# A change to a kernel

A Trainium2 kernel in raw Bass for eight cores. Each change is traced through the code before it is run; then its result is given, and at the end why.

## The inputs

From the reference program:

~~~python
kernel_name = 'mk_recurrent_d1_jaxref_4096_0382c7'
def setup_inputs(seed: int = 0):
    np.random.seed(seed)
    _w = jnp.asarray
    def _L0_attn_setup():
        import math
        import jax, jax.numpy as jnp
        import numpy as np
        NUM_HEADS = 32
        NUM_KV_HEADS = 8
        HEAD_DIM = 128
        ROPE_THETA = 10000.0
        def rotate_half(x):
            x1, x2 = jnp.split(x, 2, axis=-1)
            return jnp.concatenate((-x2, x1), axis=-1)
        def rope_cos_sin(seq_len, dim, dtype):
            pos = jnp.arange(seq_len, dtype=jnp.float32)[:, None]
            freqs = jnp.exp(-jnp.arange(0, dim, 2, dtype=jnp.float32) * (math.log(ROPE_THETA) / dim))
            ang = pos * freqs
            cos = jnp.concatenate([jnp.cos(ang), jnp.cos(ang)], axis=-1)
            sin = jnp.concatenate([jnp.sin(ang), jnp.sin(ang)], axis=-1)
            return (cos[:, None, :].astype(dtype), sin[:, None, :].astype(dtype))
        key = jax.random.key(seed)
        k1, k2, k3, k4, k5 = jax.random.split(key, 5)
        B, S, Hd = (1, 2048, 4096)
        kv_dim = NUM_KV_HEADS * HEAD_DIM
        s = 0.02
        return {'hidden_states': jax.random.normal(k1, (B, S, Hd), jnp.float32), 'Wq': jax.random.normal(k2, (Hd, Hd), jnp.float32) * s, 'Wk': jax.random.normal(k3, (kv_dim, Hd), jnp.float32) * s, 'Wv': jax.random.normal(k4, (kv_dim, Hd), jnp.float32) * s, 'Wo': jax.random.normal(k5, (Hd, Hd), jnp.float32) * s}
    _L0_attn_in = _L0_attn_setup()
    def _L0_ffn_setup():
        import jax, jax.numpy as jnp
        import numpy as np
        LORA_R = 16
        SCALE = 16.0 / np.sqrt(16.0)
        NUM_EXPERTS = 4
        TOP_K = 2
        IN_F = 4096
        OUT_F = 4096
        key = jax.random.key(seed)
        k_x, k_a, k_b, k_r = jax.random.split(key, 4)
        x = jax.random.normal(k_x, (2, 2048, IN_F), dtype=jnp.float32)
        A = jax.random.normal(k_a, (NUM_EXPERTS, LORA_R, IN_F), dtype=jnp.float32) * (1.0 / np.sqrt(IN_F))
        B = jax.random.normal(k_b, (NUM_EXPERTS, OUT_F, LORA_R), dtype=jnp.float32) * 0.02
        Wr = jax.random.normal(k_r, (NUM_EXPERTS, IN_F), dtype=jnp.float32) * 0.02
        return {'x': x, 'A': A, 'B': B, 'Wr': Wr}
    _L0_ffn_in = _L0_ffn_setup()
    _d = {
        "L0_attn_hidden_states": _L0_attn_in["hidden_states"],
        "L0_attn_Wq": _L0_attn_in["Wq"],
        "L0_attn_Wk": _L0_attn_in["Wk"],
        "L0_attn_Wv": _L0_attn_in["Wv"],
        "L0_attn_Wo": _L0_attn_in["Wo"],
        "L0_ffn_A": _L0_ffn_in["A"],
        "L0_ffn_B": _L0_ffn_in["B"],
        "L0_ffn_Wr": _L0_ffn_in["Wr"],
    }
    _x0 = _d["L0_attn_hidden_states"]
    _d["L0_attn_hidden_states"] = jax.random.normal(jax.random.fold_in(jax.random.key(seed), 1), (8, 2048, 4096), dtype=_x0.dtype)
    del _x0
    return _d
~~~

## The kernel

This version passes the check below. Parts that the changes do not touch are left out, as marked.

~~~python
import math
from contextlib import ExitStack
import numpy as np
import concourse.bass as bass
import concourse.mybir as mybir
from concourse.bass_utils import run_bass_kernel_spmd
F32 = mybir.dt.float32
BF16 = mybir.dt.bfloat16
AF = mybir.ActivationFunctionType
ALU = mybir.AluOpType
AX = mybir.AxisListType
S = 2048
H = 4096
NHB = H // 128
NQH = 32
NKV = 8
TC = 512
NC = S // TC
NOB = NQH + 2 * NKV
INV_H = 1.0 / H
ISD = 1.0 / math.sqrt(128.0)
OBS = [("K", 0, 0), ("V", 0, 0)]
for _g in range(NKV):
    OBS += [("Q", _g, 0), ("Q", _g, 1)]
    if _g + 1 < NKV:
        OBS += [("K", _g + 1, 0), ("Q", _g, 2), ("V", _g + 1, 0), ("Q", _g, 3)]
    else:
        OBS += [("Q", _g, 2), ("Q", _g, 3)]
PU = [(o, c) for c in range(NC) for o in (0, 1)] + [(o, c) for o in range(2, NOB) for c in range(NC)]
NPU = len(PU)
LAST_PU = {o: p for p, (o, c) in enumerate(PU)}
PU_OF = {(OBS[o], c): p for p, (o, c) in enumerate(PU)}
NSLOT = 4 * NPU
START = 2 * NC
def ob_block(ob):
    kind, g, n = ob
    return {"Q": 4 * g + n, "K": NQH + g, "V": NQH + NKV + g}[kind]
CHUNKS = []
for _h in range(NQH):
    for _i in range(16):
        if _i < 8:
            CHUNKS.append((_h, _i, 0, _i + 1, True))
        else:
            CHUNKS.append((_h, _i, 0, 8, False))
            CHUNKS.append((_h, _i, 1, _i + 1 - 8, True))
NCHK = len(CHUNKS)
HALVES = [(h, j, b) for h in range(NQH) for j in range(4) for b in range(1 if j < 2 else 2)]
HALF_OF = {x: n for n, x in enumerate(HALVES)}
UNITS = [(h, j) for h in range(NQH) for j in range(4)]
T_LAG = 3
EV_LAG = 4
FIRST_SLOT = 46
LAST_GROUP = 672
def slot_of(s):
    if s < LAST_GROUP:
        return FIRST_SLOT + s
    return FIRST_SLOT + LAST_GROUP + (2 * (s - LAST_GROUP)) // 3
STEPS = {}
for _s in range(NCHK + 8):
    STEPS.setdefault(slot_of(_s), []).append(_s)
LAST_CHUNK = {}
for _s, (_h, _i, _b, _n, _e) in enumerate(CHUNKS):
    LAST_CHUNK[(_h, _i // 4, _b)] = _s
    LAST_CHUNK[(_h, _i // 4)] = _s
PV_AT = {}
for _n, (_h, _j, _b) in enumerate(HALVES):
    PV_AT.setdefault(LAST_CHUNK[(_h, _j)] + EV_LAG + _b, []).append(_n)
OEV_AT = {}
for _u, (_h, _j) in enumerate(UNITS):
    OEV_AT.setdefault(LAST_CHUNK[(_h, _j)] + EV_LAG + (1 if _j < 2 else 2), []).append(_u)
OLOAD_AT = {}
for _c in range(NC):
    _u = min(u for s, us in OEV_AT.items() for u in us if slot_of(s) > 4 * (NPU - NC + _c + 1))
    OLOAD_AT.setdefault(_u, []).append(_c)
def on_scalar(s):
    return s % 2 == 1
MAX_CNT, MIN_CNT, EA_CNT, CMB_CNT = [], [], [], []
TEVD_CNT, TEVA_CNT = [], []
_mx = _mn = _ea = _cm = _td = _ta = 0
for _s, (_h, _i, _b, _n, _e) in enumerate(CHUNKS):
    _mx += 1
    _mn += _b
    _ea += _b
    if _e:
        _cm += 1 + _b
    if on_scalar(_s):
        _ta += 1
    else:
        _td += 1
    MAX_CNT.append(_mx)
    MIN_CNT.append(_mn)
    EA_CNT.append(_ea)
    CMB_CNT.append(_cm)
    TEVD_CNT.append(_td)
    TEVA_CNT.append(_ta)
ROPE_CNT, VT_CNT = [], []
_r = _v = 0
for _o, _c in PU:
    if OBS[_o][0] == "V":
        _v += 1
    else:
        _r += 1
    ROPE_CNT.append(_r)
    VT_CNT.append(_v)
NROPE, NVT = _r, _v
def build_nc():
    nc = bass.Bass("TRN2", target_bir_lowering=False)
    st = ExitStack()
    xC = nc.dram_tensor("xC", [NC, 128, NHB * TC], F32, kind="ExternalInput")
    xT = nc.dram_tensor("xT", [H, S], F32, kind="ExternalInput")
    Wblk = nc.dram_tensor("Wblk", [NOB, 128, 4096], F32, kind="ExternalInput")
    Wo_blk = nc.dram_tensor("Wo_blk", [32, 128, 4096], F32, kind="ExternalInput")
    aw_in = nc.dram_tensor("aw_blk", [128, NHB * 68], F32, kind="ExternalInput")
    bc_in = nc.dram_tensor("bcat", [64, 4096], F32, kind="ExternalInput")
    cn_in = nc.dram_tensor("consts", [128, 512], F32, kind="ExternalInput")
    cf_in = nc.dram_tensor("cf32", [128, 32], F32, kind="ExternalInput")
    tg_in = nc.dram_tensor("trig", [128, 4096], F32, kind="ExternalInput")
    outT = nc.dram_tensor("outT", [H, S], F32, kind="ExternalOutput")
    OTs = nc.dram_tensor("OTs", [NC, 128, NQH * TC], BF16, kind="Internal")
    M2s = nc.dram_tensor("M2s", [64, S], BF16, kind="Internal")
    def sem(name):
        return st.enter_context(nc.semaphore(name))
    def sb(ctx, name, shape, dt):
        return ctx.enter_context(nc.sbuf_tensor(name, shape, dt))
# ... lines 125 to 128 left out
    ident = const_sb[:, 0:128]
# ... lines 130 to 134 left out
    with ExitStack() as p1:
        trig = sb(p1, "trig_sb", [128, 2 * S], BF16)
        qraw = [sb(p1, f"qraw{i}", [128, TC], BF16) for i in range(2)]
        rot = sb(p1, "rot", [128, TC], BF16)
        kt0 = sb(p1, "kt0", [128, S], BF16)
        vt0 = sb(p1, "vt0", [128, 16, 128], BF16)
        negm = sb(p1, "negm", [128, 8], F32)
        shift = sb(p1, "shift", [128, 8], F32)
        den = sb(p1, "den", [128, 8], F32)
        ea = sb(p1, "ea", [128, 8], F32)
        dsum = sb(p1, "dsum", [128, 8], F32)
        rden = sb(p1, "rden", [128, 8], F32)
        with ExitStack() as p1b:
            kt1 = sb(p1b, "kt1", [128, S], BF16)
            vt1 = sb(p1b, "vt1", [128, 16, 128], BF16)
            qring = [sb(p1b, f"qring{i}", [128, TC], BF16) for i in range(8)]
            pr = [sb(p1b, f"pr{i}", [128, 1024], BF16) for i in range(4)]
            ptt = [sb(p1b, f"ptt{i}", [128, 8, TC], BF16) for i in range(2)]
            ost = [sb(p1b, f"ost{i}", [128, TC], BF16) for i in range(2)]
        with ExitStack() as p0:
            sq = [sb(p0, f"sq{i}", [128, 4096], BF16) for i in range(2)]
# ... lines 156 to 173 left out
    kt, vt = [kt0, kt1], [vt0, vt1]
# ... lines 175 to 180 left out
    def psums(*shapes):
        with ExitStack() as ps:
            return [ps.enter_context(nc.psum_tensor(n, s, d)) for n, s, d in shapes]
    pp0, pp1, ps0, ps1, p_pt, p_o = psums(
        ("pp0", [128, TC], F32), ("pp1", [128, TC], F32), ("ps0", [128, 1024], F32), ("ps1", [128, 1024], F32),
        ("p_pt", [128, 1024], BF16), ("p_o", [128, TC], F32))
    p_pr, p_s = [pp0, pp1], [ps0, ps1]
    _a, _b, sx0, sy0, sx1, sy1, p_g, p_aw = psums(
        ("pu0", [128, TC], F32), ("pu1", [128, TC], F32), ("sx0", [128, TC], F32), ("sy0", [128, TC], F32),
        ("sx1", [128, TC], F32), ("sy1", [128, TC], F32), ("p_g", [128, TC], F32), ("p_aw", [128, TC], F32))
# ... lines 191 to 205 left out
    s_proj, s_pev, s_rot, s_rope, s_vt, s_vev = (
        sem(n) for n in ("s_proj", "s_pev", "s_rot", "s_rope", "s_vt", "s_vev"))
    s_qk, s_max, s_min, s_exp, s_ea, s_sum2, s_rec, s_scale, s_t, s_tevd, s_teva, s_pv, s_oev = (
        sem(n) for n in ("s_qk", "s_max", "s_min", "s_exp", "s_ea", "s_sum2", "s_rec", "s_scale", "s_t", "s_tevd",
                         "s_teva", "s_pv", "s_oev"))
# ... lines 211 to 218 left out
    for t in range(4 * START, max(STEPS) + 1):
        if t in vt_at:
            pt_uses.append(("V", vt_at[t]))
        for s in STEPS.get(t, []):
            if 0 <= s - T_LAG < NCHK:
                pt_uses.append(("T", s - T_LAG))
    use_before = {u: (pt_uses[n - 1] if n else None) for n, u in enumerate(pt_uses)}
    def wait_transpose_bank(t, use):
        was = use_before[use]
        if was is None:
            return
        kind, k = was
        if kind == "V":
            t.wait_ge(s_vev, VT_CNT[k])
        elif on_scalar(k):
            t.wait_ge(s_teva, TEVA_CNT[k])
        else:
            t.wait_ge(s_tevd, TEVD_CNT[k])
    def pe_sums(t, c):
        if c >= 2:
            t.wait_ge(s_mv, 3 * (c - 1))
        for q in range(4):
            n = 4 * c + q
            t.wait_ge(s_sq, n + 1)
            for k in range(8):
                hb = 8 * q + k
                t.matmul(p_sx[c % 2][:], ones, xn[c][:, hb * TC:(hb + 1) * TC], start=(hb == 0), stop=(hb == NHB - 1))
                mm = t.matmul(p_sy[c % 2][:], ones, sq[n % 2][:, k * TC:(k + 1) * TC],
                              start=(hb == 0), stop=(hb == NHB - 1))
            mm.then_inc(s_sum, 1)
    def pe_quarter(t, p, k):
        o, c = PU[p]
        if k == 0:
            if c == 0:
                t.wait_ge(d_w[o % 2], 16 * (o // 2 + 1))
            if p < START and o == 0:
                t.wait_ge(s_xn, 8 * (c + 1))
            if p >= 2:
                t.wait_ge(s_pev, p - 1)
        for hb in range(8 * k, 8 * k + 8):
            mm = t.matmul(p_pr[p % 2][:], wg[o % 2][:, hb * 128:(hb + 1) * 128], xn[c][:, hb * TC:(hb + 1) * TC],
                          start=(hb == 0), stop=(hb == NHB - 1))
        if k == 3:
            mm.then_inc(s_proj, 1)
    def pe_transpose_v(t, p):
        t.wait_ge(s_pev, p + 1)
        wait_transpose_bank(t, ("V", p))
        for b in range(4):
            mm = t.transpose(p_pt[:, b * 128:(b + 1) * 128], qraw[p % 2][:, b * 128:(b + 1) * 128], ident)
        mm.then_inc(s_vt, 1)
    def pe_router(t, c):
        if c == 0:
            t.wait_ge(d_aw, 16)
        else:
            t.wait_ge(s_mid2, c)
        for hb in range(NHB):
            mm = t.matmul(p_aw[0:68, :], aw[:, hb * 68:(hb + 1) * 68], xn[c][:, hb * TC:(hb + 1) * TC],
                          start=(hb == 0), stop=(hb == NHB - 1))
        mm.then_inc(s_aw, 1)
    def pe_logits(t, c):
        t.wait_ge(s_lgt, c + 1)
        if c >= 1:
            t.wait_ge(s_vev, c)
        for b in range(4):
            mm = t.transpose(p_g[:, b * 4:(b + 1) * 4], lgt[0:4, b * 128:(b + 1) * 128], eye4)
        mm.then_inc(s_lgp, 1)
    def pe_gates(t, c):
        t.wait_ge(s_gch, 12 * (c + 1))
        for b in range(4):
            mm = t.matmul(p_g[0:64, b * 128:(b + 1) * 128], gx[:, b * 64:(b + 1) * 64], ident4, start=True, stop=True)
        mm.then_inc(s_gp, 1)
    def pe_start(t):
        t.wait_ge(d_const, 16)
        t.wait_ge(d_cf, 16)
        pe_sums(t, 0)
        pe_sums(t, 1)
        for c in range(NC):
            for k in range(4):
                pe_quarter(t, 2 * c, k)
            pe_router(t, c)
            pe_logits(t, c)
            for k in range(4):
                pe_quarter(t, 2 * c + 1, k)
            pe_gates(t, c)
            if c + 2 < NC:
                pe_sums(t, c + 2)
            t.wait_ge(s_g4, c + 1)
            pe_transpose_v(t, 2 * c + 1)
    def pe_scores(t, s):
        h, i, b, nb, end = CHUNKS[s]
        g, qi = h // 4, 4 * h + i // 4
        if s >= 2:
            t.wait_ge(s_exp, s - 1)
        if i % 4 == 0 and b == 0:
            t.wait_ge(s_rope, ROPE_CNT[PU_OF[(("Q", g, h % 4), i // 4)]])
        lhs = qring[qi % 8][:, (i % 4) * 128:(i % 4 + 1) * 128]
        n = nb * 128
        for x in range(0, n, 512):
            w = min(512, n - x)
            diag = end and x + w == n
            mm = t.matmul(p_s[s % 2][:, x:x + w], lhs, kt[g % 2][:, b * 1024 + x:b * 1024 + x + w],
                          start=True, stop=not diag)
            if diag:
                mm = t.matmul(p_s[s % 2][:, n - 128:n], ident, maskneg, start=False, stop=True)
        mm.then_inc(s_qk, 1)
    def pe_transpose(t, s):
        h, i, b, nb, end = CHUNKS[s]
        t.wait_ge(s_scale, s + 1)
        wait_transpose_bank(t, ("T", s))
        for k in range(nb):
            mm = t.transpose(p_pt[:, k * 128:(k + 1) * 128], pr[s % 4][:, k * 128:(k + 1) * 128], ident)
        mm.then_inc(s_t, 1)
    def pe_values(t, n):
        h, j, b = HALVES[n]
        g, u = h // 4, UNITS.index((h, j))
        last = LAST_CHUNK[(h, j, b)]
        before = last - 1 if j < 2 else last - 2
        for s in (before, last):
            if on_scalar(s):
                t.wait_ge(s_teva, TEVA_CNT[s])
            else:
                t.wait_ge(s_tevd, TEVD_CNT[s])
        if b == 0 and u >= 1:
            t.wait_ge(s_oev, u)
        if b == 0 and h % 4 == 0:
            t.wait_ge(s_vev, VT_CNT[PU_OF[(("V", g, 0), j)]])
        nkb = 4 * j + 4
        for kb in range(8 * b, min(nkb, 8 * b + 8)):
            v0 = max(0, kb - 4 * j) * 128
            mm = t.matmul(p_o[:, v0:TC], vt[g % 2][:, kb, :], ptt[n % 2][:, kb - 8 * b, v0:TC],
                          start=(kb == 0), stop=(kb == nkb - 1))
        mm.then_inc(s_pv, 1)
    def pe_output(t):
        t.wait_ge(s_oev, len(UNITS))
        t.wait_ge(s_exp, NCHK)
        t.wait_ge(d_bcat, 16)
        t.wait_ge(d_mids, 16)
        for nb in range(32):
            o = NOB + nb
            t.wait_ge(d_w[o % 2], 16 * (o // 2 + 1))
            for c in range(NC):
                k = 4 * nb + c
                if nb == 0:
                    t.wait_ge(d_o[2 * c], 16)
                    t.wait_ge(d_o[2 * c + 1], 16)
                if k >= 4:
                    t.wait_ge(s_mul, k - 3)
                t.matmul(p_dl[k % 4][:], bcat[0:64, nb * 128:(nb + 1) * 128], mids[0:64, c * TC:(c + 1) * TC],
                         start=True, stop=True).then_inc(s_dl, 1)
                for h in range(NQH):
                    mm = t.matmul(p_st[k % 4][:], wg[o % 2][:, h * 128:(h + 1) * 128], xn[c][:, h * TC:(h + 1) * TC],
                                  start=(h == 0), stop=(h == NQH - 1))
                mm.then_inc(s_st, 1)
    def pe_program(t):
        pe_start(t)
        for sl in range(4 * START, max(STEPS) + 1):
            if sl in vt_at:
                pe_transpose_v(t, vt_at[sl])
            if sl < NSLOT:
                pe_quarter(t, sl // 4, sl % 4)
            for s in STEPS.get(sl, []):
                if s < NCHK:
                    pe_scores(t, s)
                for n in PV_AT.get(s, []):
                    pe_values(t, n)
                if 0 <= s - T_LAG < NCHK:
                    pe_transpose(t, s - T_LAG)
        pe_output(t)
    def act_squares(a, c, quarters):
        for q in quarters:
            n = 4 * c + q
            a.wait_ge(d_x[n], 16)
            if n >= 2:
                a.wait_ge(s_sum, n - 1)
            a.activation(sq[n % 2][:], xn[c][:, 8 * q * TC:8 * (q + 1) * TC], AF.Square).then_inc(s_sq, 1)
    def act_rstd(a, c):
        a.wait_ge(s_mv, 3 * (c + 1))
        a.activation(lnv[:], var[:], AF.Ln, bias=EPS_c).then_inc(s_ln, 1)
        a.wait_ge(s_ln, c + 1)
        if c >= 2:
            a.wait_ge(s_xn, 8 * (c - 1))
        a.activation(rstd[c % 2][:], lnv[:], AF.Exp, scale=-0.5).then_inc(s_rstd, 1)
    def act_evict_projection(a, p):
        o, c = PU[p]
        a.wait_ge(s_proj, p + 1)
        if p >= 2:
            if OBS[PU[p - 2][0]][0] == "V":
                a.wait_ge(s_vt, VT_CNT[p - 2])
            else:
                a.wait_ge(s_rope, ROPE_CNT[p - 2])
        if OBS[o][0] == "Q":
            a.activation(qraw[p % 2][:], p_pr[p % 2][:], AF.Copy, scale=ISD).then_inc(s_pev, 1)
        else:
            a.copy(qraw[p % 2][:], p_pr[p % 2][:]).then_inc(s_pev, 1)
    def act_logits(a, c):
        a.wait_ge(s_aw, c + 1)
        if c >= 1:
            a.wait_ge(s_lgp, c)
        a.copy(lgt[0:4, :], p_aw[64:68, :]).then_inc(s_lgt, 1)
    def act_gate_exp(a, c):
        a.wait_ge(s_gch, 12 * c + 8)
        a.activation(dl[:], dl[:], AF.Exp).then_inc(s_gexp, 1)
    def act_gates(a, c):
        a.wait_ge(s_gp, c + 1)
        if c >= 1:
            a.wait_ge(s_mid2, c)
        a.copy(g4[:], p_g[0:64, :]).then_inc(s_g4, 1)
    def act_start(a):
        a.wait_ge(d_cf, 16)
# ... lines 428 to 430 left out
        act_rstd(a, 1)
        for c in range(NC):
            if c + 2 < NC:
                act_squares(a, c + 2, (0, 1))
            act_evict_projection(a, 2 * c)
# ... lines 436 to 438 left out
            act_gates(a, c)
            if c + 2 < NC:
                act_squares(a, c + 2, (2, 3))
                act_rstd(a, c + 2)
    def act_evict_transposed(a, s):
        h, i, b, nb, end = CHUNKS[s]
        n = HALF_OF[(h, i // 4, b)]
        a.wait_ge(s_t, s + 1)
        if n >= 2:
            a.wait_ge(s_pv, n - 1)
        r = i % 4
        a.copy(ptt[n % 2][:, 0:nb, r * 128:(r + 1) * 128], p_pt[:, 0:nb * 128]).then_inc(s_teva, 1)
    def act_exp(a, s):
        h, i, b, nb, end = CHUNKS[s]
        k = s % 8
        if b == 0:
            a.wait_ge(s_max, MAX_CNT[s])
            bias = negm[:, k:k + 1]
        else:
            a.wait_ge(s_min, MIN_CNT[s])
            bias = shift[:, k:k + 1]
        if s >= 4:
            a.wait_ge(s_t, s - 3)
        a.activation(pr[s % 4][:, 0:nb * 128], p_s[s % 2][:, 0:nb * 128], AF.Exp, bias=bias,
                     accum_out=den[:, k:k + 1]).then_inc(s_exp, 1)
        if b == 1:
            ka = (s - 1) % 8
            a.activation(ea[:, k:k + 1], negm[:, ka:ka + 1], AF.Exp, bias=bias, scale=-1.0).then_inc(s_ea, 1)
    def act_evict_o(a, u):
        h, j = UNITS[u]
        a.wait_ge(s_pv, HALF_OF[(h, j, 0 if j < 2 else 1)] + 1)
        if u >= 2:
            a.wait_ge(d_ost[u % 2], 16 * (u // 2))
        a.copy(ost[u % 2][:], p_o[:]).then_inc(s_oev, 1)
    def act_output(a):
        for k in range(128):
            a.wait_ge(s_dl, k + 1)
            if k >= 2:
                a.wait_ge(s_mul, k - 1)
            a.activation(gt3[k % 2][:], p_dl[k % 4][:], AF.Silu).then_inc(s_gate, 1)
    def act_program(a):
        act_start(a)
        for sl in range(4 * START, max(STEPS) + 1):
            if sl % 4 == 0 and START < sl // 4 <= NPU:
                act_evict_projection(a, sl // 4 - 1)
            for s in STEPS.get(sl, []):
                for u in OEV_AT.get(s, []):
                    act_evict_o(a, u)
                if 0 <= s - EV_LAG < NCHK and on_scalar(s - EV_LAG):
                    act_evict_transposed(a, s - EV_LAG)
                if s < NCHK:
                    act_exp(a, s)
        act_output(a)
    def dve_mean_var(v, c):
        v.wait_ge(s_sum, 4 * (c + 1))
        if c >= 1:
            v.wait_ge(s_ln, c)
        v.tensor_scalar(mean[:], p_sx[c % 2][:], INV_H, None, ALU.mult).then_inc(s_mv, 1)
        v.wait_ge(s_mv, 3 * c + 1)
        v.tensor_tensor(var[:], mean[:], mean[:], ALU.mult).then_inc(s_mv, 1)
        v.wait_ge(s_mv, 3 * c + 2)
        v.scalar_tensor_tensor(var[:], p_sy[c % 2][:], INV_H, var[:], ALU.mult, ALU.subtract).then_inc(s_mv, 1)
    def dve_normalise(v, c):
        v.wait_ge(s_rstd, c + 1)
        v.scalar_tensor_tensor(nmr[c % 2][:], mean[:], -1.0, rstd[c % 2][:], ALU.mult, ALU.mult).then_inc(s_nmr, 1)
        r_bc = bass.AP(rstd[c % 2], 0, [[TC, 128], [0, 4], [1, TC]])
        n_bc = bass.AP(nmr[c % 2], 0, [[TC, 128], [0, 4], [1, TC]])
        for q in range(8):
            x4 = bass.AP(xn[c], 4 * q * TC, [[NHB * TC, 128], [TC, 4], [1, TC]])
            v.tensor_tensor(x4, x4, r_bc, ALU.mult).then_inc(s_xm, 1)
            if q == 0:
                v.wait_ge(s_nmr, c + 1)
            v.wait_ge(s_xm, 8 * c + q + 1)
            v.tensor_tensor(x4, x4, n_bc, ALU.add).then_inc(s_xn, 1)
    def dve_rotate(v, p):
        o, c = PU[p]
        kind, g, n = OBS[o]
        r = ROPE_CNT[p] - 1
        cos = trig[:, c * TC:(c + 1) * TC]
        q = qraw[p % 2]
        v.wait_ge(s_pev, p + 1)
        if r >= 1:
            v.wait_ge(s_rope, r)
        v.tensor_tensor(rot[0:64, :], q[64:128, :], trig[64:128, S + c * TC:S + (c + 1) * TC], ALU.mult).then_inc(s_rot, 1)
        v.tensor_tensor(rot[64:128, :], q[0:64, :], trig[0:64, S + c * TC:S + (c + 1) * TC], ALU.mult).then_inc(s_rot, 1)
        v.wait_ge(s_rot, 3 * r + 2)
        v.tensor_tensor(q[:], q[:], cos, ALU.mult).then_inc(s_rot, 1)
        if kind == "Q":
            h = 4 * g + n
            dst = qring[(4 * h + c) % 8][:]
            if h >= 2:
                v.wait_ge(s_qk, LAST_CHUNK[(h - 2, c)] + 1)
        else:
            dst = kt[g % 2][:, c * TC:(c + 1) * TC]
            if g >= 2 and c == 0:
                v.wait_ge(s_qk, 96 * (g - 1))
        v.wait_ge(s_rot, 3 * r + 3)
        v.tensor_tensor(dst, q[:], rot[:], ALU.add).then_inc(s_rope, 1)
    def dve_evict_v(v, p):
        o, c = PU[p]
        g = OBS[o][1]
        v.wait_ge(s_vt, VT_CNT[p])
        if g >= 2 and c == 0:
            v.wait_ge(s_pv, 24 * (g - 1))
        v.tensor_copy(vt[g % 2][:, 4 * c:4 * c + 4, :], p_pt[:, 0:TC]).then_inc(s_vev, 1)
    def dve_router(v, c):
        n = 12 * c
        l_e = bass.AP(lg, 0, [[16, 128], [4, 4], [1, 4], [0, 4]])
        l_o = bass.AP(lg, 0, [[16, 128], [4, 4], [0, 4], [1, 4]])
        cmp4 = bass.AP(gcmp, 0, [[64, 128], [16, 4], [4, 4], [1, 4]])
        eq4 = bass.AP(geq, 0, [[64, 128], [16, 4], [4, 4], [1, 4]])
        tri4 = bass.AP(cf_sb, 8, [[32, 128], [0, 4], [1, 16]])
        eq3 = bass.AP(geq, 0, [[64, 128], [16, 4], [1, 16]])
        l3 = bass.AP(lg, 0, [[16, 128], [4, 4], [1, 4]])
        d3 = bass.AP(dl, 0, [[16, 128], [4, 4], [1, 4]])
        max_bc = bass.AP(gmax, 0, [[4, 128], [1, 4], [0, 4]])
        d_bc = bass.AP(dl, 0, [[16, 128], [1, 16], [0, 16]])
        rec_bc = bass.AP(grec, 0, [[4, 128], [1, 4], [0, 64]])
        gx3 = bass.AP(gx, 0, [[256, 128], [16, 16], [1, 16]])
        gx2 = bass.AP(gx, 0, [[256, 128], [64, 4], [1, 64]])
        v.wait_ge(s_lgp, c + 1)
        v.tensor_copy(lg[:], p_g[:, 0:16]).then_inc(s_gch, 1)
        v.wait_ge(s_gch, n + 1)
        v.tensor_tensor(cmp4, l_o, l_e, ALU.is_gt).then_inc(s_gch, 1)
        v.tensor_tensor(eq4, l_o, l_e, ALU.is_equal).then_inc(s_gch, 1)
        v.wait_ge(s_gch, n + 3)
        v.tensor_tensor(eq3, eq3, tri4, ALU.mult).then_inc(s_gch, 1)
        v.wait_ge(s_gch, n + 4)
        v.tensor_tensor(gcmp[:], gcmp[:], geq[:], ALU.add).then_inc(s_gch, 1)
        v.wait_ge(s_gch, n + 5)
        v.reduce_sum(rank[:], bass.AP(gcmp, 0, [[64, 128], [4, 16], [1, 4]]), AX.X).then_inc(s_gch, 1)
        v.reduce_max(gmax[:], l3, AX.X).then_inc(s_gch, 1)
        v.wait_ge(s_gch, n + 7)
        v.tensor_tensor(d3, l3, max_bc, ALU.subtract).then_inc(s_gch, 1)
        v.wait_ge(s_gexp, c + 1)
        v.scalar_tensor_tensor(dl[:], rank[:], 1.5, dl[:], ALU.is_lt, ALU.mult).then_inc(s_gch, 1)
        v.wait_ge(s_gch, n + 9)
        v.reduce_sum(gsum[:], d3, AX.X).then_inc(s_gch, 1)
        v.wait_ge(s_gch, n + 10)
        v.reciprocal(grec[:], gsum[:]).then_inc(s_gch, 1)
        v.wait_ge(s_gch, n + 11)
        d4 = bass.AP(dl, 0, [[16, 128], [4, 4], [1, 4], [0, 16]])
        r4 = bass.AP(grec, 0, [[4, 128], [1, 4], [0, 4], [0, 16]])
        g4d = bass.AP(gx, 0, [[256, 128], [64, 4], [16, 4], [1, 16]])
        if c >= 1:
            v.wait_ge(s_gp, c)
        v.tensor_tensor(g4d, d4, r4, ALU.mult).then_inc(s_gch, 1)
    def dve_mid(v, c):
        v.wait_ge(s_g4, c + 1)
        if c >= 1:
            v.wait_ge(d_mid2, 16 * c)
        v.tensor_tensor(mid2[:], p_aw[0:64, :], g4[:], ALU.mult).then_inc(s_mid2, 1)
    def dve_start(v):
        v.wait_ge(d_cf, 16)
# ... lines 593 to 595 left out
        dve_normalise(v, 1)
        v.wait_ge(d_trig, 16)
        for c in range(NC):
            dve_rotate(v, 2 * c)
            dve_router(v, c)
            dve_mid(v, c)
            if c + 2 < NC:
                dve_mean_var(v, c + 2)
            dve_evict_v(v, 2 * c + 1)
            if c + 2 < NC:
                dve_normalise(v, c + 2)
        v.wait_ge(d_mid2, 16 * NC)
    def dve_evict_transposed(v, s):
        h, i, b, nb, end = CHUNKS[s]
        n = HALF_OF[(h, i // 4, b)]
        v.wait_ge(s_t, s + 1)
        if n >= 2:
            v.wait_ge(s_pv, n - 1)
        r = i % 4
        v.tensor_copy(ptt[n % 2][:, 0:nb, r * 128:(r + 1) * 128], p_pt[:, 0:nb * 128]).then_inc(s_tevd, 1)
    def dve_scale(v, s):
        h, i, b, nb, end = CHUNKS[s]
        k, ka = s % 8, (s - 1) % 8
        v.wait_ge(s_exp, s + 1)
        total = den[:, k:k + 1]
        if b == 1:
            v.wait_ge(s_ea, EA_CNT[s])
            v.scalar_tensor_tensor(dsum[:, k:k + 1], den[:, ka:ka + 1], ea[:, k:k + 1], den[:, k:k + 1],
                                   ALU.mult, ALU.add).then_inc(s_sum2, 1)
            v.wait_ge(s_sum2, EA_CNT[s])
            total = dsum[:, k:k + 1]
        row = CMB_CNT[s] - EA_CNT[s]
        v.reciprocal(rden[:, k:k + 1], total).then_inc(s_rec, 1)
        v.wait_ge(s_rec, row)
        if b == 1:
            v.tensor_scalar(pr[(s - 1) % 4][:], pr[(s - 1) % 4][:], ea[:, k:k + 1], rden[:, k:k + 1],
                            ALU.mult, ALU.mult).then_inc(s_scale, 1)
        v.tensor_scalar(pr[s % 4][:, 0:nb * 128], pr[s % 4][:, 0:nb * 128], rden[:, k:k + 1], None,
                        ALU.mult).then_inc(s_scale, 1)
    def dve_max(v, s):
        h, i, b, nb, end = CHUNKS[s]
        k = s % 8
        v.wait_ge(s_qk, s + 1)
        v.tensor_reduce(negm[:, k:k + 1], p_s[s % 2][:, 0:nb * 128], AX.X, ALU.max, negate=True).then_inc(s_max, 1)
        if b == 1:
            v.wait_ge(s_max, MAX_CNT[s])
            v.tensor_tensor(shift[:, k:k + 1], negm[:, (s - 1) % 8:(s - 1) % 8 + 1], negm[:, k:k + 1],
                            ALU.min).then_inc(s_min, 1)
    def dve_output(v):
        for k in range(128):
            nb, c = k // 4, k % 4
            o3 = outst[nb % 2][:, c * TC:(c + 1) * TC]
            v.wait_ge(s_st, k + 1)
            v.wait_ge(s_gate, k + 1)
            if c == 0 and nb >= 2:
                v.wait_ge(d_out[nb % 2], 16 * (nb // 2))
            v.tensor_tensor(o3, p_st[k % 4][:], gt3[k % 2][:], ALU.mult).then_inc(s_mul, 1)
            v.wait_ge(s_mul, k + 1)
            if c == 0:
                v.wait_ge(d_xt[nb % 2], 16 * (nb // 2 + 1))
            v.tensor_tensor(o3, o3, xt3[nb % 2][:, c * TC:(c + 1) * TC], ALU.add).then_inc(s_out, 1)
    def dve_program(v):
        dve_start(v)
        for sl in range(4 * START, max(STEPS) + 1):
            if sl in vt_at:
                dve_evict_v(v, vt_at[sl])
            if sl % 4 == 0 and START < sl // 4 <= NPU and OBS[PU[sl // 4 - 1][0]][0] != "V":
                dve_rotate(v, sl // 4 - 1)
            for s in STEPS.get(sl, []):
                if 0 <= s - EV_LAG < NCHK and not on_scalar(s - EV_LAG):
                    dve_evict_transposed(v, s - EV_LAG)
                if 1 <= s <= NCHK and CHUNKS[s - 1][4]:
                    dve_scale(v, s - 1)
                if s < NCHK:
                    dve_max(v, s)
        dve_output(v)
    def pool_load_x(g, c):
        for q in range(4):
            g.dma_start(xn[c][:, 8 * q * TC:8 * (q + 1) * TC],
                        bass.AP(xC, c * 128 * NHB * TC + 8 * q * TC, [[NHB * TC, 128], [1, 8 * TC]])).then_inc(d_x[4 * c + q], 16)
    def pool_load_w(g, o):
        if o >= 2 and o - 2 < NOB:
            g.wait_ge(s_proj, LAST_PU[o - 2] + 1)
        if o - 2 >= NOB:
            g.wait_ge(s_st, 4 * (o - 2 - NOB + 1))
        if o < NOB:
            src = bass.AP(Wblk, ob_block(OBS[o]) * 128 * 4096, [[4096, 128], [1, 4096]])
        else:
            src = bass.AP(Wo_blk, (o - NOB) * 128 * 4096, [[4096, 128], [1, 4096]])
        g.dma_start(wg[o % 2][:], src).then_inc(d_w[o % 2], 16)
    def pool_program(g):
# ... lines 687 to 691 left out
        pool_load_w(g, 1)
        g.dma_start(trig[:], tg_in.ap()).then_inc(d_trig, 16)
        pool_load_x(g, 2)
        pool_load_x(g, 3)
        for o in range(2, NOB + 2):
            pool_load_w(g, o)
        g.wait_ge(s_rope, NROPE)
        g.wait_ge(s_pv, 24 * 7)
        g.dma_start(bcat[:], bc_in.ap()).then_inc(d_bcat, 16)
        for o in range(NOB + 2, NOB + 32):
            pool_load_w(g, o)
    def sp_load_o(y, c, h0, h1, d):
        y.dma_start(xn[c][:, h0 * TC:h1 * TC],
                    bass.AP(OTs, c * 128 * NQH * TC + h0 * TC, [[NQH * TC, 128], [1, (h1 - h0) * TC]])).then_inc(d, 16)
    def sp_store_o(y, u):
        h, j = UNITS[u]
        y.wait_ge(s_oev, u + 1)
        y.dma_start(bass.AP(OTs, j * 128 * NQH * TC + h * TC, [[NQH * TC, 128], [1, TC]]), ost[u % 2][:]).then_inc(d_ost[u % 2], 16)
    def sp_load_xt(y, nb):
        if nb >= 2:
            y.wait_ge(s_out, 4 * (nb - 1))
        y.dma_start(xt3[nb % 2][:], bass.AP(xT, nb * 128 * S, [[S, 128], [1, S]])).then_inc(d_xt[nb % 2], 16)
    def sp_program(y):
# ... lines 715 to 718 left out
        for u in range(len(UNITS)):
            for c in OLOAD_AT.get(u, []):
                y.wait_ge(s_proj, NPU - NC + c + 1)
                y.wait_ge(d_ost[0], 16 * 56)
                y.wait_ge(d_ost[1], 16 * 56)
# ... lines 724 to 732 left out
        for nb in range(32):
# ... lines 734 to 773 left out
    trig = np.zeros((128, 2 * S), f32)
# ... lines 775 to 800 left out
~~~

## The check

Each version is built for the chip and then run in the instruction-level simulator with its race detector on. The run must end, and the outputs must be finite and agree with the reference within bounds. A version can fail by a data race, a semaphore race, a deadlock, NaN or inf, wrong values, a read of memory that it has not written, or a refusal by the build. The simulator fills memory that was never written with NaN and refuses most reads of bytes that still belong to an earlier tile. The race detector takes semaphore waits and drains, with what follows from them, as order. Queue order serves between TensorE's matmuls and transposes, except in the row-tile case below; on another engine it does not order a compute instruction's write after an earlier compute instruction's read, whatever the distance. It also counts as data races, when nothing orders them, two engines on one PSUM bank and 32-partition quadrant, reads included; two matmuls from different row tiles of one tiling mode into one bank and quadrant; and two Pool instructions in which different Q7 cores both read or both write the same 16 partitions, the cores being counted from each operand's start partition. A wait on an engine's compute instruction covers its earlier compute instructions. Most reads of SBUF or PSUM bytes last written under another tensor's name are refused, padding included.

## Change 1, to the kernel above

~~~diff
--- before.py
+++ after.py
@@ -23,7 +23,7 @@
 for _g in range(NKV):
     OBS += [("Q", _g, 0), ("Q", _g, 1)]
     if _g + 1 < NKV:
-        OBS += [("K", _g + 1, 0), ("Q", _g, 2), ("V", _g + 1, 0), ("Q", _g, 3)]
+        OBS += [("K", _g + 1, 0), ("Q", _g, 2), ("Q", _g, 3), ("V", _g + 1, 0)]
     else:
         OBS += [("Q", _g, 2), ("Q", _g, 3)]
 PU = [(o, c) for c in range(NC) for o in (0, 1)] + [(o, c) for o in range(2, NOB) for c in range(NC)]
@@ -44,13 +44,14 @@
             CHUNKS.append((_h, _i, 0, 8, False))
             CHUNKS.append((_h, _i, 1, _i + 1 - 8, True))
 NCHK = len(CHUNKS)
-HALVES = [(h, j, b) for h in range(NQH) for j in range(4) for b in range(1 if j < 2 else 2)]
-HALF_OF = {x: n for n, x in enumerate(HALVES)}
 UNITS = [(h, j) for h in range(NQH) for j in range(4)]
-T_LAG = 3
-EV_LAG = 4
-FIRST_SLOT = 46
-LAST_GROUP = 672
+SCALE_LAG = 2
+T_LAG = 4
+PV_LAG = 5
+NP = 6
+NPT = 3
+FIRST_SLOT = 41
+LAST_GROUP = 680
 def slot_of(s):
     if s < LAST_GROUP:
         return FIRST_SLOT + s
@@ -60,20 +61,14 @@
     STEPS.setdefault(slot_of(_s), []).append(_s)
 LAST_CHUNK = {}
 for _s, (_h, _i, _b, _n, _e) in enumerate(CHUNKS):
-    LAST_CHUNK[(_h, _i // 4, _b)] = _s
     LAST_CHUNK[(_h, _i // 4)] = _s
-PV_AT = {}
-for _n, (_h, _j, _b) in enumerate(HALVES):
-    PV_AT.setdefault(LAST_CHUNK[(_h, _j)] + EV_LAG + _b, []).append(_n)
-OEV_AT = {}
-for _u, (_h, _j) in enumerate(UNITS):
-    OEV_AT.setdefault(LAST_CHUNK[(_h, _j)] + EV_LAG + (1 if _j < 2 else 2), []).append(_u)
+OEV_AT = {LAST_CHUNK[x] + PV_LAG: u for u, x in enumerate(UNITS)}
 OLOAD_AT = {}
 for _c in range(NC):
-    _u = min(u for s, us in OEV_AT.items() for u in us if slot_of(s) > 4 * (NPU - NC + _c + 1))
+    _u = min(u for s, u in OEV_AT.items() if slot_of(s) > 4 * (NPU - NC + _c + 1))
     OLOAD_AT.setdefault(_u, []).append(_c)
 def on_scalar(s):
-    return s % 2 == 1
+    return CHUNKS[s][1] >= 8
 MAX_CNT, MIN_CNT, EA_CNT, CMB_CNT = [], [], [], []
 TEVD_CNT, TEVA_CNT = [], []
 _mx = _mn = _ea = _cm = _td = _ta = 0
@@ -148,8 +143,8 @@
             kt1 = sb(p1b, "kt1", [128, S], BF16)
             vt1 = sb(p1b, "vt1", [128, 16, 128], BF16)
             qring = [sb(p1b, f"qring{i}", [128, TC], BF16) for i in range(8)]
-            pr = [sb(p1b, f"pr{i}", [128, 1024], BF16) for i in range(4)]
-            ptt = [sb(p1b, f"ptt{i}", [128, 8, TC], BF16) for i in range(2)]
+            pr = [sb(p1b, f"pr{i}", [128, 1024], BF16) for i in range(NP)]
+            ptt = [sb(p1b, f"ptt{i}", [128, 1024], BF16) for i in range(NPT)]
             ost = [sb(p1b, f"ost{i}", [128, TC], BF16) for i in range(2)]
         with ExitStack() as p0:
             sq = [sb(p0, f"sq{i}", [128, 4096], BF16) for i in range(2)]
@@ -246,19 +241,19 @@
                 mm = t.matmul(p_sy[c % 2][:], ones, sq[n % 2][:, k * TC:(k + 1) * TC],
                               start=(hb == 0), stop=(hb == NHB - 1))
             mm.then_inc(s_sum, 1)
-    def pe_quarter(t, p, k):
+    def pe_eighth(t, p, k, x):
         o, c = PU[p]
-        if k == 0:
+        if k == 0 and x == 0:
             if c == 0:
                 t.wait_ge(d_w[o % 2], 16 * (o // 2 + 1))
             if p < START and o == 0:
                 t.wait_ge(s_xn, 8 * (c + 1))
             if p >= 2:
                 t.wait_ge(s_pev, p - 1)
-        for hb in range(8 * k, 8 * k + 8):
+        for hb in range(8 * k + 4 * x, 8 * k + 4 * x + 4):
             mm = t.matmul(p_pr[p % 2][:], wg[o % 2][:, hb * 128:(hb + 1) * 128], xn[c][:, hb * TC:(hb + 1) * TC],
                           start=(hb == 0), stop=(hb == NHB - 1))
-        if k == 3:
+        if k == 3 and x == 1:
             mm.then_inc(s_proj, 1)
     def pe_transpose_v(t, p):
         t.wait_ge(s_pev, p + 1)
@@ -294,11 +289,13 @@
         pe_sums(t, 1)
         for c in range(NC):
             for k in range(4):
-                pe_quarter(t, 2 * c, k)
+                pe_eighth(t, 2 * c, k, 0)
+                pe_eighth(t, 2 * c, k, 1)
             pe_router(t, c)
             pe_logits(t, c)
             for k in range(4):
-                pe_quarter(t, 2 * c + 1, k)
+                pe_eighth(t, 2 * c + 1, k, 0)
+                pe_eighth(t, 2 * c + 1, k, 1)
             pe_gates(t, c)
             if c + 2 < NC:
                 pe_sums(t, c + 2)
@@ -326,27 +323,24 @@
         t.wait_ge(s_scale, s + 1)
         wait_transpose_bank(t, ("T", s))
         for k in range(nb):
-            mm = t.transpose(p_pt[:, k * 128:(k + 1) * 128], pr[s % 4][:, k * 128:(k + 1) * 128], ident)
+            mm = t.transpose(p_pt[:, k * 128:(k + 1) * 128], pr[s % NP][:, k * 128:(k + 1) * 128], ident)
         mm.then_inc(s_t, 1)
-    def pe_values(t, n):
-        h, j, b = HALVES[n]
-        g, u = h // 4, UNITS.index((h, j))
-        last = LAST_CHUNK[(h, j, b)]
-        before = last - 1 if j < 2 else last - 2
-        for s in (before, last):
-            if on_scalar(s):
-                t.wait_ge(s_teva, TEVA_CNT[s])
-            else:
-                t.wait_ge(s_tevd, TEVD_CNT[s])
-        if b == 0 and u >= 1:
-            t.wait_ge(s_oev, u)
-        if b == 0 and h % 4 == 0:
-            t.wait_ge(s_vev, VT_CNT[PU_OF[(("V", g, 0), j)]])
-        nkb = 4 * j + 4
-        for kb in range(8 * b, min(nkb, 8 * b + 8)):
-            v0 = max(0, kb - 4 * j) * 128
-            mm = t.matmul(p_o[:, v0:TC], vt[g % 2][:, kb, :], ptt[n % 2][:, kb - 8 * b, v0:TC],
-                          start=(kb == 0), stop=(kb == nkb - 1))
+    def pe_values(t, s):
+        h, i, b, nb, end = CHUNKS[s]
+        g, j, r = h // 4, i // 4, i % 4
+        if on_scalar(s):
+            t.wait_ge(s_teva, TEVA_CNT[s])
+        else:
+            t.wait_ge(s_tevd, TEVD_CNT[s])
+        if r == 0 and b == 0:
+            u = 4 * h + j
+            if u >= 1:
+                t.wait_ge(s_oev, u)
+            if h % 4 == 0:
+                t.wait_ge(s_vev, VT_CNT[PU_OF[(("V", g, 0), j)]])
+        for k in range(nb):
+            mm = t.matmul(p_o[:, r * 128:(r + 1) * 128], vt[g % 2][:, 8 * b + k, :], ptt[s % NPT][:, k * 128:(k + 1) * 128],
+                          start=(b == 0 and k == 0), stop=(end and k == nb - 1))
         mm.then_inc(s_pv, 1)
     def pe_output(t):
         t.wait_ge(s_oev, len(UNITS))
@@ -374,15 +368,21 @@
         for sl in range(4 * START, max(STEPS) + 1):
             if sl in vt_at:
                 pe_transpose_v(t, vt_at[sl])
-            if sl < NSLOT:
-                pe_quarter(t, sl // 4, sl % 4)
-            for s in STEPS.get(sl, []):
+            steps = STEPS.get(sl, [])
+            for n, s in enumerate(steps):
+                if 0 <= s - T_LAG < NCHK:
+                    pe_transpose(t, s - T_LAG)
+                if n == 0 and sl < NSLOT:
+                    pe_eighth(t, sl // 4, sl % 4, 0)
                 if s < NCHK:
                     pe_scores(t, s)
-                for n in PV_AT.get(s, []):
-                    pe_values(t, n)
-                if 0 <= s - T_LAG < NCHK:
-                    pe_transpose(t, s - T_LAG)
+                if 0 <= s - PV_LAG < NCHK:
+                    pe_values(t, s - PV_LAG)
+                if n == 0 and sl < NSLOT:
+                    pe_eighth(t, sl // 4, sl % 4, 1)
+            if not steps:
+                pe_eighth(t, sl // 4, sl % 4, 0)
+                pe_eighth(t, sl // 4, sl % 4, 1)
         pe_output(t)
     def act_squares(a, c, quarters):
         for q in quarters:
@@ -441,13 +441,11 @@
                 act_squares(a, c + 2, (2, 3))
                 act_rstd(a, c + 2)
     def act_evict_transposed(a, s):
-        h, i, b, nb, end = CHUNKS[s]
-        n = HALF_OF[(h, i // 4, b)]
+        n = CHUNKS[s][3] * 128
         a.wait_ge(s_t, s + 1)
-        if n >= 2:
-            a.wait_ge(s_pv, n - 1)
-        r = i % 4
-        a.copy(ptt[n % 2][:, 0:nb, r * 128:(r + 1) * 128], p_pt[:, 0:nb * 128]).then_inc(s_teva, 1)
+        if s >= NPT:
+            a.wait_ge(s_pv, s - NPT + 1)
+        a.copy(ptt[s % NPT][:, 0:n], p_pt[:, 0:n]).then_inc(s_teva, 1)
     def act_exp(a, s):
         h, i, b, nb, end = CHUNKS[s]
         k = s % 8
@@ -457,16 +455,15 @@
         else:
             a.wait_ge(s_min, MIN_CNT[s])
             bias = shift[:, k:k + 1]
-        if s >= 4:
-            a.wait_ge(s_t, s - 3)
-        a.activation(pr[s % 4][:, 0:nb * 128], p_s[s % 2][:, 0:nb * 128], AF.Exp, bias=bias,
+        if s >= NP:
+            a.wait_ge(s_t, s - NP + 1)
+        a.activation(pr[s % NP][:, 0:nb * 128], p_s[s % 2][:, 0:nb * 128], AF.Exp, bias=bias,
                      accum_out=den[:, k:k + 1]).then_inc(s_exp, 1)
         if b == 1:
             ka = (s - 1) % 8
             a.activation(ea[:, k:k + 1], negm[:, ka:ka + 1], AF.Exp, bias=bias, scale=-1.0).then_inc(s_ea, 1)
     def act_evict_o(a, u):
-        h, j = UNITS[u]
-        a.wait_ge(s_pv, HALF_OF[(h, j, 0 if j < 2 else 1)] + 1)
+        a.wait_ge(s_pv, LAST_CHUNK[UNITS[u]] + 1)
         if u >= 2:
             a.wait_ge(d_ost[u % 2], 16 * (u // 2))
         a.copy(ost[u % 2][:], p_o[:]).then_inc(s_oev, 1)
@@ -482,12 +479,12 @@
             if sl % 4 == 0 and START < sl // 4 <= NPU:
                 act_evict_projection(a, sl // 4 - 1)
             for s in STEPS.get(sl, []):
-                for u in OEV_AT.get(s, []):
-                    act_evict_o(a, u)
-                if 0 <= s - EV_LAG < NCHK and on_scalar(s - EV_LAG):
-                    act_evict_transposed(a, s - EV_LAG)
-                if s < NCHK:
-                    act_exp(a, s)
+                if 0 <= s - T_LAG < NCHK and on_scalar(s - T_LAG):
+                    act_evict_transposed(a, s - T_LAG)
+                if 0 <= s - 1 < NCHK:
+                    act_exp(a, s - 1)
+                if s in OEV_AT:
+                    act_evict_o(a, OEV_AT[s])
         act_output(a)
     def dve_mean_var(v, c):
         v.wait_ge(s_sum, 4 * (c + 1))
@@ -510,36 +507,42 @@
                 v.wait_ge(s_nmr, c + 1)
             v.wait_ge(s_xm, 8 * c + q + 1)
             v.tensor_tensor(x4, x4, n_bc, ALU.add).then_inc(s_xn, 1)
-    def dve_rotate(v, p):
+    def dve_rotate(v, p, part):
         o, c = PU[p]
         kind, g, n = OBS[o]
         r = ROPE_CNT[p] - 1
         cos = trig[:, c * TC:(c + 1) * TC]
         q = qraw[p % 2]
-        v.wait_ge(s_pev, p + 1)
-        if r >= 1:
-            v.wait_ge(s_rope, r)
-        v.tensor_tensor(rot[0:64, :], q[64:128, :], trig[64:128, S + c * TC:S + (c + 1) * TC], ALU.mult).then_inc(s_rot, 1)
-        v.tensor_tensor(rot[64:128, :], q[0:64, :], trig[0:64, S + c * TC:S + (c + 1) * TC], ALU.mult).then_inc(s_rot, 1)
-        v.wait_ge(s_rot, 3 * r + 2)
-        v.tensor_tensor(q[:], q[:], cos, ALU.mult).then_inc(s_rot, 1)
-        if kind == "Q":
-            h = 4 * g + n
-            dst = qring[(4 * h + c) % 8][:]
-            if h >= 2:
-                v.wait_ge(s_qk, LAST_CHUNK[(h - 2, c)] + 1)
+        if part == 0:
+            v.wait_ge(s_pev, p + 1)
+            if r >= 1:
+                v.wait_ge(s_rope, r)
+            v.tensor_tensor(rot[0:64, :], q[64:128, :], trig[64:128, S + c * TC:S + (c + 1) * TC],
+                            ALU.mult).then_inc(s_rot, 1)
+        elif part == 1:
+            v.tensor_tensor(rot[64:128, :], q[0:64, :], trig[0:64, S + c * TC:S + (c + 1) * TC],
+                            ALU.mult).then_inc(s_rot, 1)
+        elif part == 2:
+            v.wait_ge(s_rot, 3 * r + 2)
+            v.tensor_tensor(q[:], q[:], cos, ALU.mult).then_inc(s_rot, 1)
         else:
-            dst = kt[g % 2][:, c * TC:(c + 1) * TC]
-            if g >= 2 and c == 0:
-                v.wait_ge(s_qk, 96 * (g - 1))
-        v.wait_ge(s_rot, 3 * r + 3)
-        v.tensor_tensor(dst, q[:], rot[:], ALU.add).then_inc(s_rope, 1)
+            if kind == "Q":
+                h = 4 * g + n
+                dst = qring[(4 * h + c) % 8][:]
+                if h >= 2:
+                    v.wait_ge(s_qk, LAST_CHUNK[(h - 2, c)] + 1)
+            else:
+                dst = kt[g % 2][:, c * TC:(c + 1) * TC]
+                if g >= 2 and c == 0:
+                    v.wait_ge(s_qk, 96 * (g - 1))
+            v.wait_ge(s_rot, 3 * r + 3)
+            v.tensor_tensor(dst, q[:], rot[:], ALU.add).then_inc(s_rope, 1)
     def dve_evict_v(v, p):
         o, c = PU[p]
         g = OBS[o][1]
         v.wait_ge(s_vt, VT_CNT[p])
         if g >= 2 and c == 0:
-            v.wait_ge(s_pv, 24 * (g - 1))
+            v.wait_ge(s_pv, 96 * (g - 1))
         v.tensor_copy(vt[g % 2][:, 4 * c:4 * c + 4, :], p_pt[:, 0:TC]).then_inc(s_vev, 1)
     def dve_router(v, c):
         n = 12 * c
@@ -596,7 +599,8 @@
         dve_normalise(v, 1)
         v.wait_ge(d_trig, 16)
         for c in range(NC):
-            dve_rotate(v, 2 * c)
+            for part in range(4):
+                dve_rotate(v, 2 * c, part)
             dve_router(v, c)
             dve_mid(v, c)
             if c + 2 < NC:
@@ -606,13 +610,11 @@
                 dve_normalise(v, c + 2)
         v.wait_ge(d_mid2, 16 * NC)
     def dve_evict_transposed(v, s):
-        h, i, b, nb, end = CHUNKS[s]
-        n = HALF_OF[(h, i // 4, b)]
+        n = CHUNKS[s][3] * 128
         v.wait_ge(s_t, s + 1)
-        if n >= 2:
-            v.wait_ge(s_pv, n - 1)
-        r = i % 4
-        v.tensor_copy(ptt[n % 2][:, 0:nb, r * 128:(r + 1) * 128], p_pt[:, 0:nb * 128]).then_inc(s_tevd, 1)
+        if s >= NPT:
+            v.wait_ge(s_pv, s - NPT + 1)
+        v.tensor_copy(ptt[s % NPT][:, 0:n], p_pt[:, 0:n]).then_inc(s_tevd, 1)
     def dve_scale(v, s):
         h, i, b, nb, end = CHUNKS[s]
         k, ka = s % 8, (s - 1) % 8
@@ -628,9 +630,9 @@
         v.reciprocal(rden[:, k:k + 1], total).then_inc(s_rec, 1)
         v.wait_ge(s_rec, row)
         if b == 1:
-            v.tensor_scalar(pr[(s - 1) % 4][:], pr[(s - 1) % 4][:], ea[:, k:k + 1], rden[:, k:k + 1],
+            v.tensor_scalar(pr[(s - 1) % NP][:], pr[(s - 1) % NP][:], ea[:, k:k + 1], rden[:, k:k + 1],
                             ALU.mult, ALU.mult).then_inc(s_scale, 1)
-        v.tensor_scalar(pr[s % 4][:, 0:nb * 128], pr[s % 4][:, 0:nb * 128], rden[:, k:k + 1], None,
+        v.tensor_scalar(pr[s % NP][:, 0:nb * 128], pr[s % NP][:, 0:nb * 128], rden[:, k:k + 1], None,
                         ALU.mult).then_inc(s_scale, 1)
     def dve_max(v, s):
         h, i, b, nb, end = CHUNKS[s]
@@ -659,15 +661,19 @@
         for sl in range(4 * START, max(STEPS) + 1):
             if sl in vt_at:
                 dve_evict_v(v, vt_at[sl])
-            if sl % 4 == 0 and START < sl // 4 <= NPU and OBS[PU[sl // 4 - 1][0]][0] != "V":
-                dve_rotate(v, sl // 4 - 1)
-            for s in STEPS.get(sl, []):
-                if 0 <= s - EV_LAG < NCHK and not on_scalar(s - EV_LAG):
-                    dve_evict_transposed(v, s - EV_LAG)
-                if 1 <= s <= NCHK and CHUNKS[s - 1][4]:
-                    dve_scale(v, s - 1)
+            rotated = sl // 4 - 1 if START < sl // 4 <= NPU and OBS[PU[sl // 4 - 1][0]][0] != "V" else None
+            steps = STEPS.get(sl, [])
+            for n, s in enumerate(steps):
+                if 0 <= s - T_LAG < NCHK and not on_scalar(s - T_LAG):
+                    dve_evict_transposed(v, s - T_LAG)
+                if 0 <= s - SCALE_LAG < NCHK and CHUNKS[s - SCALE_LAG][4]:
+                    dve_scale(v, s - SCALE_LAG)
+                if n == 0 and rotated is not None:
+                    dve_rotate(v, rotated, sl % 4)
                 if s < NCHK:
                     dve_max(v, s)
+            if not steps and rotated is not None:
+                dve_rotate(v, rotated, sl % 4)
         dve_output(v)
     def pool_load_x(g, c):
         for q in range(4):
@@ -696,7 +702,7 @@
         for o in range(2, NOB + 2):
             pool_load_w(g, o)
         g.wait_ge(s_rope, NROPE)
-        g.wait_ge(s_pv, 24 * 7)
+        g.wait_ge(s_pv, 96 * 7)
         g.dma_start(bcat[:], bc_in.ap()).then_inc(d_bcat, 16)
         for o in range(NOB + 2, NOB + 32):
             pool_load_w(g, o)
~~~

### Trace

1. The hunks, in order.
 - `OBS`: V of the next group moves behind Q3.
 - The constants drop `HALVES`, `PV_AT` and `EV_LAG`, and add SCALE_LAG 2, T_LAG 4, PV_LAG 5, NP 6, NPT 3, FIRST_SLOT 41, LAST_GROUP 680.
 - `OEV_AT` becomes one unit per step, and `on_scalar` becomes `CHUNKS[s][1] >= 8`.
 - `pr` grows to six buffers; `ptt` becomes three of [128, 1024].
 - `pe_quarter` splits into `pe_eighth`.
 - `pe_values` goes per chunk, with s_pv counted per chunk.
 - The PE, ACT and DVE step orders change.
 - `dve_rotate` is split into four parts.
 - The s_pv constants go from 24 to 96 per group.

2. Counts. Each head has 8 + 16 = 24 chunks, so NCHK = 768 and a group of four heads has 96. The waits `96 * (g - 1)` and `96 * 7` match one s_pv increment per chunk. NPU = 192, NSLOT = 768, START = 8. Steps run to 775, which is slot 721 + 190 // 3 = 784. The last values run at step 772 and the last `OEV_AT` is 767 + 5 = 772, so both fit.

3. Projection coverage. Slots 32 to 40 have no step and take the `if not steps` branch. From 41 to 784 every slot has one or two steps: 680 and 681 share slot 721, 682 has 722. `n == 0` issues each eighth once. The last projection ends in slot 767. The rotation parts of p sit in slots 4(p+1) to 4(p+1)+3, for p = 191 in 768 to 771, so no part is lost.

4. Does Q arrive before its scores on in-order queues? Q(g,0) has p = 24g + 8 + c, so its last part is at slot 96g + 39 + 4c. Scores for c = 0 are at 96g + 41, c = 1 at 45 against 43, c = 2 at 49 against 47. Q(g,2) has p = 24g + 20: 87 against 89. Q(g,3): 103 against 113. In the last group Q2 ends at 743 and step 720 is slot 747; its c = 2 ends at 751 against 753. Q3 c = 2 ends at 767 against step 752, slot 769; c = 3 at 771 against 774. The producer always has the lower slot.

5. K and V. K(g+1) starts rotating at 96g + 68. Its wait `s_qk >= 96g` is met at slot 96g + 40. V(g+1) has p = 24g + 28 + c, so its projection is evicted at 96g + 116 + 4c. Its `s_pv >= 96g` is met by values at step 96g + 4, slot 96g + 45. First use is at step 96(g+1) + 5, about slot 96g + 142. The `vt_at` definition is left out. A slot within a few of the ACT eviction leaves room. The wait `s_vev` in `pe_values` guards the data in any case.

6. Can the step loop cycle? At step s PE transposes s-4, which needs `s_scale >= s-3`. For a pair (a, a+1), both scales run at DVE step a+3 and the transpose of a is at step a+4. Scale s-2 needs exp s-2, issued at ACT step s-1. Scores s needs exp s-2, also step s-1. Exp s-1 at ACT step s needs max s-1 at DVE step s-1. Eviction s-4 needs `s_pv >= s-6`, values s-7, PE step s-2. Values s-5 needs eviction s-5, step s-1. Every wait points to an earlier step, or to an earlier point in the same step, as eviction s-4 does on transpose s-4.

7. `act_evict_o(u)` sits at the step whose values finish the unit, behind that step's exp. The next unit's first values, one step later, wait `s_oev >= u+1`. No cycle appears, and no PE write meets the ACT read of the p_o bank.

8. Does `start=(b == 0 and k == 0)` damage p_o? The four 128-column groups share one bank, and the Trainium skill's PSUM page says a first_mm matmul clears the written bits of the whole 2 KiB bank, not its data. Groups run strictly in order: chunks (i,0) and (i,1) are adjacent, so r is complete before r+1 starts. Completed columns keep their data. Later k finds its own bits set and adds. No two groups are open together.

9. Buffer reuse. `pr[s % 6]`: exp s waits `s_t >= s-5`, so transpose s-6 is done. `ptt[s % 3]`: eviction waits `s_pv >= s-2`, so values s-3 has read it, whichever engine wrote it. The transposes read the nb blocks that exp and scale wrote, and values read exactly columns 0 to nb*128 that the eviction wrote.

10. The eight-entry statistics. Max s writes negm[s % 8] after s_qk, hence after exp s-2 on ACT, which covers ea of s-7. den[s % 8] is written by exp s after max s, and DVE has scale s-3 before that. rden: scale s waits exp s, which waits transpose s-6, which waits scale s-6 and covers s-8. Each overwrite has a semaphore path, not only queue order.

11. p_pt. `pt_uses` walks slots as V first, then T by step, with T_LAG; PE issues in that order. TEVA and TEVD are rebuilt with the new `on_scalar`, so `wait_transpose_bank` names the true evicting engine. ACT evictions stay monotonic in s. The V wait on T s-5 is met at the previous step.

12. Rotation split. Part 0 waits `s_rope >= r`, protecting rot; part 2 waits `3r+2` before overwriting q; part 3 waits `3r+3`. DVE work placed between touches neither rot nor qraw. The next-but-one projection's eviction waits ROPE_CNT, done at slot 4p-1.

13. Space and overlay. pr adds 4096 bytes per partition and ptt drops 10240, so the block shrinks by 6144. pr4 and pr5 now lie over start-phase bytes where ptt lay. Exp waits max, which follows all of the DVE start (ending in `d_mid2`) and, through scores, rope and s_pev, the PE and ACT starts. The output-phase placement and SP's waits before its first xt3 load are left out; pr and ptt boundaries move under them, which cannot be judged here.

14. Output loads. OLOAD units become 122, 122, 123 and 124, all past 112, so `16 * 56` on both d_ost can be met. For unit 122 the s_proj waits finish by slot 759, before its own store at slot 761. `act_evict_o` serialises stores per parity, so the threshold is not filled early by other transfers.

15. Weighing. No cycle, miscount or unordered overwrite follows from the printed lines. The riskiest access is the per-chunk write to the shared p_o bank, closed by the adjacent chunk order and `t.wait_ge(s_oev, u)`. The remaining doubt is the overlay with output buffers in unprinted lines. The forecast is a pass.

Verdict before the run: it passes the check (chance of passing: 84 in 100).

### Result

The version passed the check. It also gave the right result on a Trainium2 chip.

## Why change 1 passed

A near version failed with a data race:

~~~text
PsumBankConflict: PSUM bank conflict (core 0): DVE READ(p_pt) and the earlier Activation READ(p_pt) both use PSUM bank 6, partitions 0-31, and nothing orders them: the earlier instruction is Activation instruction #53 and engine DVE is only synchronized with Activation instructions through #51.
Prior Instruction I-26870 : ACT TensorCopy out=[dt.bfloat16@ptt1_set+128:[[1024, 128], [1, 128]]] in=[dt.bfloat16@p_pt_set+128:[[1024, 128], [1, 128]]]  update:S[s_teva]++1
Current Instruction I-33165 : DVE TensorCopy out=[dt.bfloat16@ptt1_set:[[1024, 128], [1, 128]]] in=[dt.bfloat16@p_pt_set:[[1024, 128], [1, 128]]]  update:S[s_tevd]++1
~~~

From that version to this one (the hunks that bear on the fault; 4 others are left out):

~~~diff
--- before.py
+++ after.py
@@ -69,8 +69,8 @@
     OLOAD_AT.setdefault(_u, []).append(_c)
 def on_scalar(s):
-    return CHUNKS[s][3] // 2
+    return CHUNKS[s][1] >= 8
 MAX_CNT, MIN_CNT, EA_CNT, CMB_CNT = [], [], [], []
-TEVA_CNT = []
-_mx = _mn = _ea = _cm = _ta = 0
+TEVD_CNT, TEVA_CNT = [], []
+_mx = _mn = _ea = _cm = _td = _ta = 0
 for _s, (_h, _i, _b, _n, _e) in enumerate(CHUNKS):
     _mx += 1
@@ -223,8 +226,8 @@
         if kind == "V":
             t.wait_ge(s_vev, VT_CNT[k])
+        elif on_scalar(k):
+            t.wait_ge(s_teva, TEVA_CNT[k])
         else:
-            t.wait_ge(s_tevd, k + 1)
-            if on_scalar(k):
-                t.wait_ge(s_teva, TEVA_CNT[k])
+            t.wait_ge(s_tevd, TEVD_CNT[k])
     def pe_sums(t, c):
         if c >= 2:
@@ -438,9 +442,9 @@
                 act_rstd(a, c + 2)
     def act_evict_transposed(a, s):
-        n, m = CHUNKS[s][3] * 128, on_scalar(s) * 128
+        n = CHUNKS[s][3] * 128
         a.wait_ge(s_t, s + 1)
         if s >= NPT:
             a.wait_ge(s_pv, s - NPT + 1)
-        a.copy(ptt[s % NPT][:, n - m:n], p_pt[:, n - m:n]).then_inc(s_teva, 1)
+        a.copy(ptt[s % NPT][:, 0:n], p_pt[:, 0:n]).then_inc(s_teva, 1)
     def act_exp(a, s):
         h, i, b, nb, end = CHUNKS[s]
@@ -607,9 +611,9 @@
         v.wait_ge(d_mid2, 16 * NC)
     def dve_evict_transposed(v, s):
-        m = (CHUNKS[s][3] - on_scalar(s)) * 128
+        n = CHUNKS[s][3] * 128
         v.wait_ge(s_t, s + 1)
         if s >= NPT:
             v.wait_ge(s_pv, s - NPT + 1)
-        v.tensor_copy(ptt[s % NPT][:, 0:m], p_pt[:, 0:m]).then_inc(s_tevd, 1)
+        v.tensor_copy(ptt[s % NPT][:, 0:n], p_pt[:, 0:n]).then_inc(s_tevd, 1)
     def dve_scale(v, s):
         h, i, b, nb, end = CHUNKS[s]
@@ -661,5 +665,5 @@
             steps = STEPS.get(sl, [])
             for n, s in enumerate(steps):
-                if 0 <= s - T_LAG < NCHK:
+                if 0 <= s - T_LAG < NCHK and not on_scalar(s - T_LAG):
                     dve_evict_transposed(v, s - T_LAG)
                 if 0 <= s - SCALE_LAG < NCHK and CHUNKS[s - SCALE_LAG][4]:
~~~

The easiest break was two engines reading the transpose bank `p_pt` together. The passing version sends each chunk to one engine: `return CHUNKS[s][1] >= 8`, with the ACT program testing `on_scalar(s - T_LAG)` and the DVE program `not on_scalar(s - T_LAG)`. A change of engine between chunks is ordered too: the later eviction waits for `s_t`, and that transpose first waited in `wait_transpose_bank` for `s_teva` or `s_tevd` (`s_vev` where a V transpose, which itself waited there, came between) of the engine that emptied the bank.

The near version returned `CHUNKS[s][3] // 2` blocks for ACT, which read `p_pt[:, n - m:n]`, while DVE read `p_pt[:, 0:m]` of the same chunk. Both evictions waited only for `s_t` and, from chunk `NPT` on, for `s_pv`; neither waited for the other. The message fits a chunk of two blocks with `s % 3 == 1`: ACT at offset 128, DVE at 0, each 128 wide, both into `ptt1`. That is the `i` = 1 chunk of some head, likely chunk 1.

The deciding rule is in the message and in the Trainium skill's PSUM page: two engines on one bank and 32-partition quadrant conflict, reads at disjoint columns included. The near version on a chip: not run.

The trace in hindsight. The forecast was right. Step 11 decided it for the bank in the message: the rebuilt counts make `wait_transpose_bank` name the one engine that evicted the previous use. Steps 6, 8 and 9 close the cycle, `p_o` and buffer reuse risks. Step 15 calls the `p_o` write the riskiest access; the neighbouring failure was in `p_pt`, which step 11 had already closed. Step 5 left `vt_at` open and step 13 the output-phase placement, both on left-out lines; the pass settles both for the simulator, and the correct result on the chip agrees.

To carry over. When evictions from a PSUM bank move between ACT and DVE, check that each use of the bank is read by one engine, or that a semaphore orders the two; disjoint columns do not separate them. Check also that the wait before the bank's next write counts the engine that really read it.
